# A change to a kernel

A Trainium2 kernel in raw Bass. Each change is traced through the code before it is run; then its result is given, and at the end why.

## The inputs

From the reference program:

~~~python
kernel_name = 'mk_seq_postln_d1_jaxref_r4_5dff55'
~~~

The reference program's inputs, by name, type and shape:

~~~text
L0_attn_x: float32 [4, 1024, 256]
L0_attn_in_proj_w: float32 [768, 256]
L0_attn_in_proj_b: float32 [768]
L0_attn_out_proj_w: float32 [256, 256]
L0_attn_out_proj_b: float32 [256]
L0_ffn_router_weight: float32 [16, 256]
L0_ffn_e_bias: float32 [16]
L0_ffn_gate_w: float32 [16, 128, 256]
L0_ffn_up_w: float32 [16, 128, 256]
L0_ffn_down_w: float32 [16, 256, 128]
L0_ffn_sh_gate_w: float32 [256, 256]
L0_ffn_sh_up_w: float32 [256, 256]
L0_ffn_sh_down_w: float32 [256, 256]
~~~

## The kernel

This version passes the check below. Parts that the changes do not touch are left out, as marked.

~~~python
import concourse.bass as bass
from concourse import mybir
from contextlib import ExitStack
F32 = mybir.dt.float32
F16 = mybir.dt.float16
ALU = mybir.AluOpType
ACT = mybir.ActivationFunctionType
AX = mybir.AxisListType
P = 128
B, S, D = 4, 1024, 256
T = B * S
H, HD = 16, 16
WIN = 64
NE, I, NSH, TOPK = 16, 128, 2, 4
NX = NE + NSH
EPS = 1e-5
CH = 512
NC = T // CH
NT = CH // P
KD = D // P
NH2 = S // CH
WSC = 64.0
BIG = 32768.0
HG = 4
NG = H // HG
NR = B * NG
VW = HG * (HD + 1)
MR = 112
# ... lines 29 to 35 left out
        for piece, (lo, hi) in enumerate([(0, min(w, CH)), (CH, w)]):
# ... lines 37 to 40 left out
UNITS = max_units()
NU = len(UNITS)
NEEDS = [0, next(u for u, (t, _, _, hi, _) in enumerate(UNITS) if t * P >= CH or hi > CH)]
SECOND = next(u for u, (t, *_) in enumerate(UNITS) if t * P >= CH)
TAIL = 5
def share(slot):
    cols = [(qc + 1) * CH - q0 for qc, _, q0 in SLOTS]
    lo, hi = (NU * sum(cols[:n]) // sum(cols) for n in (slot, slot + 1))
    return [((n - TAIL) % NU, n >= TAIL) for n in range(lo, hi)]
def settle(eng, sem):
    eng.sem_inc(sem, 1)
def wait(eng, sem, value):
    if not (isinstance(value, int) and value <= 0):
        eng.wait_ge(sem, value)
def rounds(eng, n, body):
    body(0, 0, 0)
    body(1, 1, 0)
    with eng.Fori(1, n // 2 - 1) as i:
        body(i * 2, 0, i)
        body(i * 2 + 1, 1, i)
    body(n - 2, 0, n // 2 - 1)
    body(n - 1, 1, n // 2 - 1, last=True)
def attention_moe(nc, x, xT, winT, bqkT, bvr, woutT, bout, rwT, ebias, gwT, uwT, dwT, sgT, suT, sdT, out):
    with ExitStack() as ctx:
        q_dram = nc.dram_tensor("q_dram", [2, B * D // 2, NH2, 2, CH], F16).ap()
        k_dram = nc.dram_tensor("k_dram", [2, B * D // 2, NH2, 2, CH], F16).ap()
        c_dram = nc.dram_tensor("c_dram", [NE, T], F32).ap()
        banks = [ctx.enter_context(nc.psum_tensor(f"bank{i}", [P, CH], F32)) for i in range(8)]
        def keep(name, shape, dt):
            return ctx.enter_context(nc.sbuf_tensor(name, shape, dt))
        def opener(where, prefix):
            def sb(name, shape, dt):
                return where.enter_context(nc.sbuf_tensor(prefix + name, shape, dt))
            def sems(names):
# ... lines 75 to 93 stand in the diff
    bqk = sb("bqk", [P, 4], F32)
    bqs = sb("bqs", [P, 4], F32)
    bv = sb("bv", [P, NG, HG * HD], F32)
    xf = [sb(f"xf{p}", [P, KD, CH], F32) for p in range(2)]
    xh = [sb(f"xh{p}", [P, KD, CH], F16) for p in range(2)]
# ... lines 99 to 227 stand in the diff
    mx = sb("mx", [P, 2, NH2, HG, NT], F32)
    mT = [sb(f"mT{half}", [HG * NT, P], F16) for half in range(NH2)]
# ... lines 230 to 241 stand in the diff
    LAST_OF = [max(u for u in range(NST) if u % 3 == n) for n in range(3)]
# ... lines 243 to 248 stand in the diff
    def split_of(w, n):
        return (w["g"][:, :, bass.ds(n, 1), :].squeeze(2), w["u"][:, :, bass.ds(n, 1), :].squeeze(2),
                w["d"][:, bass.ds(n, 1), :].squeeze(1))
# ... lines 252 to 257 stand in the diff
                        a = src[:, bass.ds(G * (2 * HD) + e * HD, HD), half].rearrange("s d i t -> s d (i t)")
                        to = dst[:, half, n * e:n * e + 2, :].rearrange("p i t -> p (i t)")
                        at = 64 * e + both_at
                        sp.dma_start(to[at:at + 2 * HD], a).then_inc(stacked[half][p], 16)
                        at = 64 * e + one_at
                        sp.dma_start(to[at:at + HD], a[0]).then_inc(stacked[half][p], 16)
            def load_raw(n, p):
                wait(sp, s["w_lo"], (n - 1) * 3)
# ... lines 266 to 269 left out
                else:
                    gs, us = (a[:, bass.ds(n - NSH, 1), :].squeeze(1).rearrange("(k p) i -> k p i", p=P)
                              for a in (gwT, uwT))
                    src = dwT[:, bass.ds(n - NSH, 1), :].squeeze(1)
                for kk in range(KD):
                    sp.dma_start(g[:, kk, :], gs[kk]).then_inc(raw_loaded[p], 16)
                    sp.dma_start(u[:, kk, :], us[kk]).then_inc(raw_loaded[p], 16)
                sp.dma_start(d, src).then_inc(raw_loaded[p], 16)
            def put_max(G, p, half):
# ... lines 279 to 290 stand in the diff
                put_max(G, p, 1)
                load_raw(G + NSH, p)
                if more:
                    sp.wait_ge(s["st_ready"], G * NST + FIRST * HG)
                    stack(G + 2, p, 0)
                if not last:
                    put_max(G + 1, 1 - p, 0)
                if more:
                    sp.wait_ge(s["st_ready"], G * NST + NST)
                    stack(G + 2, p, 1)
            rounds(sp, NR, body)
        @block.gpsimd
        def _(pool):
            pool.memset(idb[:], 0.0).then_inc(s["zeroed"], 1)
            pool.memset(tri[:], 0.0).then_inc(s["zeroed"], 1)
            pool.memset(triT[:], 0.0).then_inc(s["zeroed"], 1)
            pool.wait_ge(s["zeroed"], 3)
            pool.affine_select(out=idb[:], in_=idb[:], compare_op=ALU.not_equal, fill=BIG, base=0,
                               pattern=[[-1, P]], channel_multiplier=1).then_inc(s["tri_done"], 1)
            pool.affine_select(out=tri[:], in_=tri[:], compare_op=ALU.is_ge, fill=-BIG, base=0,
# ... lines 311 to 316 stand in the diff
                pool.tensor_copy(VG[p][:], v_all[:, bass.ds(G, 1), :, :].squeeze(1)).then_inc(s["v_copied"], 1)
            def body(G, p, k, last=False):
                if not last:
                    copy_v(G + 1, 1 - p)
            copy_v(0, 0)
            rounds(pool, NR, body)
        @block.tensor
        def _(pe):
            def scores(G, p, k, u):
                t, piece, lo, hi, heads = UNITS[u]
                bank = sbank[u % 3]
                for half in range(NH2):
                    if u == NEEDS[half]:
                        pe.wait_ge(stacked[half][p], k * 128 + 128)
                wait(pe, s["max_done"], G * NU + u - 2)
                for n, h in enumerate(heads):
                    at = n * (hi - lo)
                    m0, m1 = max(lo, P * t + WIN), hi
                    mm = pe.matmul(bank[:, at:at + hi - lo], QS[p][0:MR, t // NT, h, t % NT * P:t % NT * P + P],
                                   KS[p][0:MR, piece, h % 2, 0:hi - lo], start=True, stop=(m1 <= m0))
                    if m1 > m0:
                        mm = pe.matmul(bank[:, at + m0 - lo:at + hi - lo], idb[:],
                                       tri[:, m0 - P * t - WIN:m1 - P * t - WIN], start=False, stop=True)
                mm.then_inc(s["s_ready"], 1)
            def scoresT(G, p, k, i, h):
# ... lines 342 to 345 left out
                wait(pe, s["exp_done"], G * NST + (u - 2 if u >= 3 else LAST_OF[u] - NST + 1))
                q1 = (qc + 1) * CH
                m0, m1 = q0, min(q1, kt * P + WIN)
                bank = stbank[u % 3]
                mm = pe.matmul(bank[:, 0:q1 - q0], KS[p][0:MR + 1, kt // NT, h % 2, kt % NT * P:kt % NT * P + P],
                               QS[p][0:MR + 1, qc, h, q0 - qc * CH:CH], start=True, stop=(m1 <= m0))
                if m1 > m0:
                    at = m0 - (kt * P - WIN)
                    mm = pe.matmul(bank[:, 0:m1 - m0], idb[:], triT[:, at:at + m1 - m0], start=False, stop=True)
                mm.then_inc(s["st_ready"], 1)
            def weighted(G, p, i):
# ... lines 357 to 359 left out
                if kt == 0:
                    wait(pe, s["ot_done"], G * NH2 + qc)
                pe.wait_ge(s["exp_done"], G * NST + (i + 1) * HG)
                for h in range(HG):
                    mm = pe.matmul(otbank[32 * h:32 * h + HD + 1, q0 - qc * CH:CH], VG[p][:, kt, h:VW:HG],
                                   PT[(p + i) % 2][h][:, 0:(qc + 1) * CH - q0], start=(kt == 0),
                                   stop=(i in HALF), skip_group_check=True)
                mm.then_inc(s["pv_done"], 1)
            def maxT(G, half):
                pe.wait_ge(s["both_max"], G * NH2 + half + 1)
                if half:
                    pe.wait_ge(s["mT_done"], G * NH2 + 1)
                else:
                    wait(pe, s["o_done"], NH2 * G - 1)
                pe.transpose(aux[0:HG * NT, 0:P], mx[:, 0, half].rearrange("p h t -> p (h t)"), ident[:])\
                  .then_inc(s["mT_ready"], 1)
            def outT(G, qc):
                pe.wait_ge(s["ot_done"], G * NH2 + qc + 1)
                if qc and not (isinstance(G, int) and G == NR - 1):
                    pe.wait_ge(s["mT_done"], (G + 1) * NH2 + NH2)
                else:
                    wait(pe, s["o_done"], G * NH2 + qc)
# ... lines 382 to 390 stand in the diff
                def some_scores(units):
                    for u, ahead in units:
                        if not ahead:
                            scores(G, p, k, u)
                        elif not last:
                            scores(G + 1, 1 - p, k + p, u)
                for i in range(NSL):
                    rest = share(i)
                    for h in range(HG):
                        scoresT(G, p, k, i, h)
                        some_scores(rest[h:h + 1])
                    some_scores(rest[HG:])
                    if i:
                        weighted(G, p, i - 1)
                    if i == MAXT[1]:
                        maxT(G, 1)
                    if i == OTT[1] and not (isinstance(G, int) and G == 0):
                        outT(G - 1, 1)
                    if i == OTT[0]:
                        outT(G, 0)
                    if i == MAXT[0] and not last:
                        maxT(G + 1, 0)
                weighted(G, p, NSL - 1)
            rounds(pe, NR, body)
# ... lines 415 to 420 stand in the diff
                    act.mul(dst, src, WSC).then_inc(s["w_hi"], 1)
            def exp(G, p, i, h):
                qc, kt, q0 = SLOTS[i]
                u = i * HG + h
                act.wait_ge(s["st_ready"], G * NST + u + 1)
                if h == 0:
                    wait(act, s["pv_done"], G * NSL + i - 1)
                w = (qc + 1) * CH - q0
                act.activation(PT[(p + i) % 2][h][:, 0:w], stbank[u % 3][:, 0:w], ACT.Exp).then_inc(s["exp_done"], 1)
            def out_copy(G, qc):
                act.wait_ge(s["pv_done"], G * NSL + HALF[qc] + 1)
                wait(act, s["ott_ready"], G * NH2 + qc)
                act.copy(OTs[:], otbank[:]).then_inc(s["ot_done"], 1)
            def mT_copy(G, p, k, half):
                act.wait_ge(s["mT_ready"], G * NH2 + half + 1)
# ... lines 436 to 441 stand in the diff
            def body(G, p, k, last=False):
                for i in range(NSL):
                    for h in range(HG):
                        exp(G, p, i, h)
                    if i == 0 and not (isinstance(G, int) and G == 0):
                        out_copy(G - 1, NH2 - 1)
                    if i == HALF[0] + 1:
                        out_copy(G, 0)
                    if i == HALF[0]:
                        split_hi(G + NSH, p, k + 1)
                    if i == MAXT[1]:
                        mT_copy(G, p, k, 1)
                    if i == MAXT[0] and not last:
                        mT_copy(G + 1, 1 - p, k + p, 0)
            rounds(act, NR, body)
# ... lines 457 to 469 stand in the diff
                dve.wait_ge(s["s_ready"], G * NU + u + 1)
                if u in (0, SECOND):
                    wait(dve, s["mT_ready"], G * NH2 - 1 + (u == SECOND))
                dve.tensor_reduce(mx[:, piece, t // NT, heads[0]:heads[0] + n, t % NT],
                                  sbank[u % 3][:, 0:n * w].rearrange("p (h k) -> p h k", h=n),
                                  AX.X, ALU.max).then_inc(s["max_done"], 1)
            def both(G, half):
                dve.wait_ge(s["max_done"], G * NU + (NU if half else SECOND))
                a, b = (mx[:, n, half, :, 0 if half else NT - 1:NT] for n in range(2))
                dve.tensor_tensor(a, a, b, op=ALU.max).then_inc(s["both_max"], 1)
            def normal(G, qc):
# ... lines 481 to 483 left out
                dve.reciprocal(rec[:].unsqueeze(3), o[:, :, :, HD:HD + 1]).then_inc(s["rec_done"], 1)
                dve.wait_ge(s["rec_done"], n + 1)
                dst = o_all[:, qc, bass.ds(G, 1), :, :].squeeze(1)
                for j in range(NT):
                    mm = dve.tensor_tensor(dst[:, j, :].rearrange("p (h d) -> p h d", d=HD), o[:, j, :, 0:HD],
                                           rec[:, j, :].unsqueeze(2).to_broadcast([P, HG, HD]), op=ALU.mult)
                mm.then_inc(s["o_done"], 1)
            def split_lo(n, p):
                for i, (src, hi_, dst) in enumerate(zip(parts(raw[p]), split_of(wh, n), split_of(wl, n))):
# ... lines 493 to 500 stand in the diff
            def body(G, p, k, last=False):
                for i in range(NSL):
                    for u, ahead in share(i):
                        if not ahead:
                            smax(G, p, u)
                        elif not last:
                            smax(G + 1, 1 - p, u)
                    if i == MAXT[1]:
                        both(G, 1)
                    if i == OTT[1] and not (isinstance(G, int) and G == 0):
                        normal(G - 1, 1)
                    if i == OTT[0]:
                        normal(G, 0)
                    if i == MAXT[0] - 1 and not last:
                        both(G + 1, 0)
                    if i == HALF[0] + 1:
                        split_lo(G + NSH, p)
            rounds(dve, NR, body)
            normal(NR - 1, NH2 - 1)
def experts(nc, sb, sems, banks, ident, o_all, wh, wl, c_dram, x, woutT, bout, rwT, ebias, out):
    G, U, Y, X = banks[0:2], banks[2:4], banks[4:6], banks[6:8]
    NCB, NHB = 4, 3
# ... lines 523 to 534 left out
    zz, st, mv, ve, rstd = ([sb(f"{n}{w}", [P, *shape], F32) for w in range(2)] for n, shape in
# ... lines 536 to 555 left out
    s = sems("""w_loaded consts rw_hi rw_lo on_copied ont_ready ont_done xb_loaded xb_done y_ready z_done
# ... lines 557 to 559 left out
    c_loaded = list(sems(" ".join(f"c_loaded{i}" for i in range(NCB))).values())
# ... lines 561 to 567 left out
    with nc.Block() as block:
        @block.sync
        def _(sp):
            sp.dma_start(wo[:], woutT.rearrange("(k p) n -> p k n", p=P)).then_inc(s["w_loaded"], 16)
            sp.dma_start(rwf[:], rwT.rearrange("(k p) n -> p k n", p=P)).then_inc(s["w_loaded"], 16)
            sp.dma_start(bo[:], bout.partition_broadcast(P)).then_inc(s["w_loaded"], 16)
            sp.dma_start(eb[:], ebias.partition_broadcast(P)).then_inc(s["w_loaded"], 16)
            def load_x(c):
                wait(sp, s["z_done"], c * 2)
                sp.dma_start(xb[:], x[bass.ds(c * CH, CH), :].rearrange("(j p) n -> p j n", p=P))\
                  .then_inc(s["xb_loaded"], 16)
            def store_c(c):
                sp.wait_ge(s["cT_done"], c + 1)
                sp.dma_start(c_dram[:, bass.ds(c * CH, CH)], cT[:]).then_inc(s["cT_written"], 16)
            def load_c(t, e):
# ... lines 583 to 585 left out
                wait(sp, s["sc_done"], t * NE + e - NCB + 1)
                sp.dma_start(cb[e % NCB][:], c_dram[e, bass.ds(t * CH, CH)].partition_broadcast(P))\
                  .then_inc(c_loaded[e % NCB], 16)
            def body(t, first=False, last=False):
                for e in range(NE):
                    load_c(t, e)
                    if e == 8 and not first:
                        sp.wait_ge(s["out_ready"], t * NT)
                        sp.dma_start(out[bass.ds((t - 1) * CH, CH), :].rearrange("(j p) n -> p j n", p=P), oo[:])\
                          .then_inc(s["out_written"], 16)
                    if e == 4 and not last:
                        load_x2(t)
                    if e == NE - 1 and not last:
                        store_c(t + 1)
# ... lines 600 to 614 left out
        def _(pool):
# ... lines 616 to 618 left out
            pool.affine_select(out=tri[:], in_=tri[:], compare_op=ALU.is_gt, fill=0.0, base=0,
                               pattern=[[1, NE], [-1, NE]], channel_multiplier=0).then_inc(s["consts"], 1)
            pool.wait_ge(s["w_loaded"], 64)
            def add_bo(c):
                pool.wait_ge(s["xb_loaded"], c * 16 + 16)
                for j in range(NT):
                    last_ = pool.tensor_tensor(xb[:, j, :], xb[:, j, :], bo[:], op=ALU.add)
# ... lines 626 to 650 left out
        def _(pe):
            def step(c, what):
                if what == "ont":
                    pe.wait_ge(s["on_copied"], c + 1)
                    for k in range(KD):
                        wait(pe, s["x1_lo"], c * KD)
                        wait(pe, s["cT_done"], c)
                        for j in range(NT):
                            mm = pe.transpose(X[k][:, j * P:j * P + P], On[:, j, k * P:k * P + P], ident[:])
                        mm.then_inc(s["ont_ready"], 1)
                elif what == "y":
                    pe.wait_ge(s["ont_done"], c * KD + KD)
                    for j in range(NT):
                        for k in range(KD):
                            mm = pe.matmul(X[j // 2][:, (j % 2) * D:(j % 2) * D + D], OnT[:, k, j * P:j * P + P],
                                           wo[:, k, :], start=(k == 0), stop=(k == KD - 1))
                    mm.then_inc(s["y_ready"], 1)
                elif what == "x1t":
                    pe.wait_ge(s["x1_done"], c * NT + NT)
                    for k in range(KD):
                        for j in range(NT):
                            mm = pe.transpose(X[k][:, j * P:j * P + P], x1c[:, j, k * P:k * P + P], ident[:])
                        mm.then_inc(s["x1t_ready"], 1)
                elif what == "logits":
                    pe.wait_ge(s["x1_lo"], c * KD + KD)
                    for j in range(NT):
                        i = 0
                        for a, w in ((x1h, rwh), (x1l, rwh), (x1h, rwl)):
                            for k in range(KD):
                                mm = pe.matmul(X[0][:, j * NE:j * NE + NE], a[:, k, bass.ds(c * CH + j * P, P)],
# ... lines 681 to 714 left out
            def body(t, first=False, last=False):
                for n in range(NX):
                    up(t, n)
                    if n >= LAG:
                        down(t, n - LAG)
                    elif not first:
                        down(t - 1, NX - LAG + n)
                    if n in STEPS and not last:
                        step(t + 1, STEPS[n])
# ... lines 724 to 730 left out
        def _(act):
            act.wait_ge(s["w_loaded"], 64)
            act.mul(rwh[:], rwf[:], WSC).then_inc(s["rw_hi"], 1)
            def step(c, what):
                if what == "on":
                    wait(act, s["ont_ready"], c * KD)
                    for j in range(NT):
                        mm = act.copy(On[:, j, :].rearrange("p (g n) -> p g n", g=NG), kept(c)[:, :, j, :])
# ... lines 739 to 748 left out
                elif what == "logits":
                    act.wait_ge(s["lg_ready"], c + 1)
                    wait(act, s["c_done"], c)
                    act.activation(th[:].rearrange("p j e -> p (j e)"), X[0][:, 0:NT * NE], ACT.Tanh,
                                   scale=0.5 / WSC).then_inc(s["th_done"], 1)
# ... lines 754 to 769 left out
            def body(t, last=False):
                for n in range(NX):
                    silu(t, n)
                    high(t, n)
                    if n in STEPS and not last:
                        step(t + 1, STEPS[n])
# ... lines 776 to 780 left out
        def _(dve):
# ... lines 782 to 797 left out
            def step(c, what):
# ... lines 799 to 811 left out
                elif what == "x1t":
                    for k in range(KD):
                        dve.wait_ge(s["x1_hi"], c * KD + k + 1)
                        dve.tensor_tensor(x1l[:, k, bass.ds(c * CH, CH)], X[k][:], x1h[:, k, bass.ds(c * CH, CH)],
                                          op=ALU.subtract).then_inc(s["x1_lo"], 1)
# ... lines 817 to 819 left out
            def route(c, part):
# ... lines 821 to 858 left out
                else:
# ... lines 860 to 868 left out
                    wait(dve, s["cT_ready"], c)
                    dve.tensor_scalar(cw[:], vm[:], 2.5, None, op0=ALU.mult).then_inc(s["c_done"], 1)
                assert done[0] == (FROM + [0])[part + 1], done
            def gated(t, n):
                N = t * NX + n
                dve.wait_ge(s["silu_done"], N + 1)
                if n >= NSH:
                    e = n - NSH
                    dve.wait_ge(c_loaded[e % NCB], (t * (NE // NCB) + e // NCB) * 16 + 16)
                    dve.tensor_tensor(sg[n % 2][:], sg[n % 2][:], cb[e % NCB][:], op=ALU.mult).then_inc(s["sc_done"], 1)
                    dve.wait_ge(s["sc_done"], t * NE + e + 1)
                dve.wait_ge(s["u_ready"], N + 1)
                wait(dve, s["lo_done"], N - 1)
                wait(dve, s["hi_done"], N - 1)
                dve.scalar_tensor_tensor(hf[n % 2][:], U[n % 2][:], 1.0 / WSC, sg[n % 2][:],
                                         op0=ALU.mult, op1=ALU.mult).then_inc(s["h_done"], 1)
            def low(t, n):
                N = t * NX + n
                dve.wait_ge(s["hi_done"], N + 1)
                wait(dve, s["down_done"], N - NHB + 1)
                dve.tensor_tensor(hl[n % NHB][:], hf[n % 2][:], hh[n % NHB][:], op=ALU.subtract)\
                   .then_inc(s["lo_done"], 1)
            def residual(t):
                dve.wait_ge(s["down_done"], t * NX + NX)
                dve.wait_ge(s["x1_kept"], t + 1)
                for j in range(NT):
                    y = Y[j // 2][:, (j % 2) * D:(j % 2) * D + D].rearrange("p (g n) -> p g n", g=NG)
                    dve.scalar_tensor_tensor(zz[1][:, j, :].rearrange("p (g n) -> p g n", g=NG), y, 1.0 / WSC,
                                             kept(t)[:, :, j, :], op0=ALU.mult, op1=ALU.add).then_inc(s["z2_done"], 1)
            def finish(t, n):
                if n == LAG:
                    residual(t)
                elif n == LAG + 1:
                    variance(1, t, s["z2_done"], NT, s["stats2_done"], s["var2_done"])
                elif n == LAG + 3:
                    dve.wait_ge(s["rstd2_done"], t + 1)
                    wait(dve, s["out_written"], t * 16)
                    norm(1, oo, s["out_ready"])
            for what in STEPS.values():
# ... lines 908 to 917 stand in the diff
            with dve.Fori(1, NC - 1) as t:
                body(t)
            body(NC - 1, last=True)
            for n in range(NX):
                finish(NC - 1, n)
def halves_first(a):
    return a.reshape(B, NH2, CH, D).swapaxes(0, 1).reshape(T, D)
# ... lines 925 to 962 left out
~~~

## The check

Each version is built for the chip and then run in the instruction-level simulator with its race detector on. The run must end, and the outputs must be finite and agree with the reference within bounds. A version can fail by a data race, a semaphore race, a deadlock, NaN or inf, wrong values, a read of memory that it has not written, or a refusal by the build. The simulator fills memory that was never written with NaN and refuses most reads of bytes that still belong to an earlier tile.

## Change 1, to the kernel above

~~~diff
--- before.py
+++ after.py
@@ -75,19 +75,17 @@
                 return {n: where.enter_context(nc.semaphore(prefix + n)) for n in names.split()}
             return sb, sems
         ident = keep("ident", [P, P], F32)
+        with ExitStack() as st:
+            proj = projection_memory(opener(st, "p_")[0])
         o_all = keep("o_all", [P, NH2, NR, NT, HG * HD], F32)
         wh = {"g": keep("gh", [P, KD, NX, I], F16), "u": keep("uh", [P, KD, NX, I], F16), "d": keep("dh", [P, NX, D], F16)}
         wl = {"g": keep("gl", [P, KD, NX, I], F16), "u": keep("ul", [P, KD, NX, I], F16), "d": keep("dl", [P, NX, D], F16)}
-        with ExitStack() as att:
-            v_all = att.enter_context(nc.sbuf_tensor("v_all", [P, NR, S // P, VW], F32))
-            with ExitStack() as st:
-                projection(nc, *opener(st, "p_"), banks, ident, v_all, q_dram, k_dram, xT, winT, bqkT, bvr)
-            with ExitStack() as st:
-                attention(nc, *opener(st, "a_"), banks, ident, v_all, o_all, wh, wl, q_dram, k_dram,
-                          gwT, uwT, dwT, sgT, suT, sdT)
+        with ExitStack() as st:
+            attention(nc, st, banks, ident, proj, o_all, wh, wl, q_dram, k_dram, xT, winT, bqkT, bvr,
+                      gwT, uwT, dwT, sgT, suT, sdT)
         with ExitStack() as st:
             experts(nc, *opener(st, "e_"), banks, ident, o_all, wh, wl, c_dram, x, woutT, bout, rwT, ebias, out)
-def projection(nc, sb, sems, banks, ident, v_all, q_dram, k_dram, xT, winT, bqkT, bvr):
+def projection_memory(sb):
     stage = sb("stage", [P, KD, 3 * D], F32)
     winh = sb("winh", [P, KD, 3 * D], F16)
     winl = sb("winl", [P, KD, 3 * D], F16)
@@ -99,129 +97,17 @@
     xl = [sb(f"xl{p}", [P, KD, CH], F16) for p in range(2)]
     qkf = [sb(f"qkf{m}", [P, CH], F32) for m in range(4)]
     qk16 = [sb(f"qk16{p}", [P, 2, 4, CH], F16) for p in range(2)]
-    s = sems("""w_loaded b_loaded w_hi w_lo bias_done ident_zero ident_done ones_done x_loaded0 x_loaded1 x_hi
-        x_split proj_ready qk_f32 qk_hi qk_lo v_done qk_written0 qk_written1 settled""")
-    x_loaded = [s["x_loaded0"], s["x_loaded1"]]
-    qk_written = [s["qk_written0"], s["qk_written1"]]
-    NM = 6
-    with nc.Block() as block:
-        @block.sync
-        def _(sp):
-            def load_x(c, p):
-                sp.dma_start(xf[p][:], xT[:, bass.ds(c * CH, CH)].rearrange("(k p) t -> p k t", p=P))\
-                  .then_inc(x_loaded[p], 16)
-            load_x(0, 0)
-            for k in range(KD):
-                sp.dma_start(stage[:, k, :], winT.rearrange("(k p) n -> p k n", p=P)[:, k]).then_inc(s["w_loaded"], 16)
-            sp.dma_start(bqk[:], bqkT).then_inc(s["b_loaded"], 16)
-            sp.dma_start(bv[:].rearrange("p g n -> p (g n)"), bvr.partition_broadcast(P)).then_inc(s["b_loaded"], 16)
-            load_x(1, 1)
-            def body(c, p, k, last=False):
-                if not (isinstance(c, int) and c >= NC - 2):
-                    sp.wait_ge(s["x_split"], c + 1)
-                    load_x(c + 2, p)
-                sp.wait_ge(s["qk_lo"], c * 4 + 4)
-                settle(sp, s["settled"])
-                for part in range(2):
-                    for m in range(4):
-                        dst = (q_dram, k_dram)[m // 2][part, bass.ds(k * (D // 2) + (m % 2) * HD * HG, HD * HG), p]
-                        sp.dma_start(dst, qk16[p][:, part, m, :])\
-                          .then_inc(qk_written[p], 16)
-            rounds(sp, NC, body)
-            for p in range(2):
-                sp.wait_ge(qk_written[p], 128 * (NC // 2))
-        @block.gpsimd
-        def _(pool):
-            pool.memset(ident[:], 0.0).then_inc(s["ident_zero"], 1)
-            pool.memset(v_all[:, :, :, HG * HD:VW], 1.0).then_inc(s["ones_done"], 1)
-            pool.wait_ge(s["ident_zero"], 1)
-            pool.affine_select(out=ident[:], in_=ident[:], compare_op=ALU.not_equal, fill=1.0, base=0,
-                               pattern=[[-1, P]], channel_multiplier=1).then_inc(s["ident_done"], 1)
-            def split_x(c, p):
-                pool.wait_ge(s["x_hi"], c + 1)
-                settle(pool, s["settled"])
-                pool.tensor_tensor(xl[p][:], xf[p][:], xh[p][:], op=ALU.subtract).then_inc(s["x_split"], 1)
-            def body(c, p, k, last=False):
-                if not last:
-                    split_x(c + 1, 1 - p)
-                for m in range(4):
-                    pool.wait_ge(s["qk_hi"], c * 4 + m + 1)
-                    pool.tensor_tensor(qk16[p][:, 1, m, :], qkf[m][:], qk16[p][:, 0, m, :], op=ALU.subtract)\
-                        .then_inc(s["qk_lo"], 1)
-            split_x(0, 0)
-            rounds(pool, NC, body)
-        @block.tensor
-        def _(pe):
-            pe.wait_ge(s["w_lo"], 1)
-            def body(c, p, k, last=False):
-                pe.wait_ge(s["x_split"], c + 1)
-                for m in range(NM):
-                    bank = banks[m]
-                    if m < 4:
-                        wait(pe, s["qk_f32"], c * 4 - 4 + m + 1)
-                    else:
-                        wait(pe, s["v_done"], c * NT - NT + 2 * (m - 3))
-                    for half in range(1 if m < 4 else 2):
-                        n = 0
-                        for w, xx in ((winh, xh[p]), (winh, xl[p]), (winl, xh[p])):
-                            for kk in range(KD):
-                                if m < 4:
-                                    mm = pe.matmul(bank[:], w[:, kk, m * P:m * P + P], xx[:, kk, :],
-                                                   start=(n == 0), stop=(n == 5))
-                                else:
-                                    lo = (2 * (m - 4) + half) * P
-                                    mm = pe.matmul(bank[:, half * D:half * D + D], xx[:, kk, lo:lo + P],
-                                                   w[:, kk, 2 * D:3 * D], start=(n == 0), stop=(n == 5))
-                                n += 1
-                    mm.then_inc(s["proj_ready"], 1)
-            rounds(pe, NC, body)
-        @block.scalar
-        def _(act):
-            def hi_x(c, p, k):
-                act.wait_ge(x_loaded[p], k * 16 + 16)
-                wait(act, s["proj_ready"], (c - 1) * NM)
-                act.copy(xh[p][:], xf[p][:]).then_inc(s["x_hi"], 1)
-            act.wait_ge(s["w_loaded"], 16 * KD)
-            act.mul(winh[:], stage[:], WSC).then_inc(s["w_hi"], 1)
-            hi_x(0, 0, 0)
-            act.wait_ge(s["b_loaded"], 32)
-            act.mul(bqs[:, 0:2], bqk[:, 0:2], HD ** -0.5).then_inc(s["bias_done"], 1)
-            act.copy(bqs[:, 2:4], bqk[:, 2:4]).then_inc(s["bias_done"], 1)
-            act.wait_ge(s["bias_done"], 2)
-            def body(c, p, k, last=False):
-                if not last:
-                    hi_x(c + 1, 1 - p, k + p)
-                for m in range(4):
-                    act.wait_ge(s["proj_ready"], c * NM + m + 1)
-                    wait(act, s["qk_lo"], c * 4 - 4 + m + 1)
-                    scale = (HD ** -0.5 if m < 2 else 1.0) / WSC
-                    act.activation(qkf[m][:], banks[m][:], ACT.Identity, bias=bqs[:, m:m + 1], scale=scale)\
-                       .then_inc(s["qk_f32"], 1)
-            rounds(act, NC, body)
-        @block.vector
-        def _(dve):
-            dve.wait_ge(s["w_hi"], 1)
-            dve.scalar_tensor_tensor(winl[:], stage[:], WSC, winh[:], op0=ALU.mult, op1=ALU.subtract)\
-               .then_inc(s["w_lo"], 1)
-            dve.wait_ge(s["b_loaded"], 32)
-            def body(c, p, k, last=False):
-                for m in range(4):
-                    dve.wait_ge(s["qk_f32"], c * 4 + m + 1)
-                    if m == 0:
-                        wait(dve, qk_written[p], k * 128)
-                    dve.tensor_copy(qk16[p][:, 0, m, :], qkf[m][:]).then_inc(s["qk_hi"], 1)
-                for j in range(NT):
-                    dve.wait_ge(s["proj_ready"], c * NM + 5 + j // 2)
-                    dve.scalar_tensor_tensor(v_all[:, bass.ds(k * NG, NG), p * NT + j, 0:HG * HD],
-                                             banks[4 + j // 2][:, (j % 2) * D:(j % 2) * D + D]
-                                             .rearrange("p (g n) -> p g n", g=NG), 1.0 / WSC, bv[:],
-                                             op0=ALU.mult, op1=ALU.add).then_inc(s["v_done"], 1)
-            rounds(dve, NC, body)
-def attention(nc, sb, sems, banks, ident, v_all, o_all, wh, wl, q_dram, k_dram, gwT, uwT, dwT, sgT, suT, sdT):
+    return xf, xh, xl, qkf, qk16, stage, winh, winl, bqk, bqs, bv
+def attention(nc, ctx, banks, ident, proj, o_all, wh, wl, q_dram, k_dram, xT, winT, bqkT, bvr, gwT,
+              uwT, dwT, sgT, suT, sdT):
+    def sb(name, shape, dt):
+        return ctx.enter_context(nc.sbuf_tensor(name, shape, dt))
+    def sems(names, prefix="a_"):
+        return {n: ctx.enter_context(nc.semaphore(prefix + n)) for n in names.split()}
+    v_all = sb("v_all", [P, NR, S // P, VW], F32)
     QS = [sb(f"QS{p}", [P, NH2, HG, CH], F16) for p in range(2)]
     KS = [sb(f"KS{p}", [P, NH2, HG // 2, CH], F16) for p in range(2)]
     VG = [sb(f"VG{p}", [P, S // P, VW], F32) for p in range(2)]
-    PT = [[sb(f"PT{p}{h}", [P, CH], F32) for h in range(HG)] for p in range(2)]
     idb = sb("idb", [P, P], F16)
     tri = sb("tri", [P, P], F16)
     triT = sb("triT", [P, P], F16)
@@ -230,12 +116,22 @@
     OTs = sb("OTs", [P, CH], F32)
     rec = sb("rec", [P, NT, HG], F32)
     raw = [sb(f"raw{p}", [P, 2 * KD * I + D], F32) for p in range(2)]
+    xf, xh, xl, qkf, qk16, stage, winh, winl, bqk, bqs, bv = proj
+    PT = [[sb(f"PT{p}{h}", [P, CH], F32) for h in range(HG)] for p in range(2)]
+    j = sems("""w_loaded b_loaded w_hi w_lo bias_done ident_zero ident_done ones_done x_loaded0 x_loaded1 x_hi
+        x_split proj_ready qk_f32 qk_hi qk_lo v_done qk_written0 qk_written1 """, "p_")
+    x_loaded = [j["x_loaded0"], j["x_loaded1"]]
+    qk_written = [j["qk_written0"], j["qk_written1"]]
     s = sems("""zeroed stack_zero tri_done stack_const otb_zero stacked00 stacked01 stacked10 stacked11 negmax00 negmax01 negmax10 negmax11 v_copied s_ready
         max_done both_max mT_ready mT_done st_ready exp_done pv_done ot_done ott_ready rec_done o_done
         raw_loaded0 raw_loaded1 w_hi w_lo settled""")
     stacked = [[s[f"stacked{half}{p}"] for p in range(2)] for half in range(NH2)]
     negmax = [[s[f"negmax{half}{p}"] for p in range(2)] for half in range(NH2)]
     raw_loaded = [s["raw_loaded0"], s["raw_loaded1"]]
+    NM = 6
+    pbank = [banks[3 + m % 2] for m in range(4)] + banks[5:7]
+    FIRST_S = [[range(*((NU - TAIL) * (n * NM + m + d) // (2 * NM) for d in range(2))) for m in range(NM)]
+               for n in range(2)]
     sbank, stbank, otbank, aux = banks[0:3], banks[3:6], banks[6], banks[7]
     NRAW = 2 * KD + 1
     NST = NSL * HG
@@ -243,6 +139,8 @@
     HALF = [max(i for i, sl in enumerate(SLOTS) if sl[0] == qc) for qc in range(NH2)]
     FIRST = 1 + max(i for i, (qc, kt, _) in enumerate(SLOTS) if qc == 0 or kt < CH // P)
     MAXT, OTT = [FIRST, 1], [HALF[0] + 3, 2]
+    def first_scores(c, m):
+        return FIRST_S[c - NC + 2][m] if isinstance(c, int) and c >= NC - 2 else ()
     def parts(w):
         return (w[:, 0:KD * I].rearrange("p (k i) -> p k i", k=KD),
                 w[:, KD * I:2 * KD * I].rearrange("p (k i) -> p k i", k=KD), w[:, 2 * KD * I:])
@@ -252,6 +150,23 @@
     with nc.Block() as block:
         @block.sync
         def _(sp):
+            def load_x(c, p):
+                sp.dma_start(xf[p][:], xT[:, bass.ds(c * CH, CH)].rearrange("(k p) t -> p k t", p=P))\
+                  .then_inc(x_loaded[p], 16)
+            load_x(0, 0)
+            for k in range(KD):
+                sp.dma_start(stage[:, k, :], winT.rearrange("(k p) n -> p k n", p=P)[:, k]).then_inc(j["w_loaded"], 16)
+            sp.dma_start(bqk[:], bqkT).then_inc(j["b_loaded"], 16)
+            sp.dma_start(bv[:].rearrange("p g n -> p (g n)"), bvr.partition_broadcast(P)).then_inc(j["b_loaded"], 16)
+            load_x(1, 1)
+            def project(c, p, k, last=False):
+                sp.wait_ge(j["qk_lo"], c * 4 + 4)
+                settle(sp, s["settled"])
+                for part in range(2):
+                    for m in range(4):
+                        dst = (q_dram, k_dram)[m // 2][part, bass.ds(k * (D // 2) + (m % 2) * HD * HG, HD * HG), p]
+                        sp.dma_start(dst, qk16[p][:, part, m, :])\
+                          .then_inc(qk_written[p], 16)
             def stack(G, p, half):
                 for e in range(2):
                     for dst, src, n, both_at, one_at in ((QS[p], q_dram, HG // 2, 0, 2 * HD), (KS[p], k_dram, 0, HD, 0)):
@@ -279,12 +194,24 @@
                 sp.wait_ge(s["mT_done"], G * NH2 + half + 1)
                 sp.dma_start(QS[p][MR:MR + 1, half, :, :].rearrange("o h t -> o (h t)"), mT[half][:])\
                   .then_inc(negmax[half][p], 16)
+            project(0, 0, 0)
+            project(1, 1, 0)
+            for p in range(2):
+                sp.wait_ge(qk_written[p], 128)
             sp.wait_ge(s["stack_const"], 4)
-            for G in range(2):
-                for half in range(NH2):
-                    stack(G, G, half)
+            stack(0, 0, 0)
+            with sp.Fori(1, NC // 2 - 1) as i:
+                project(i * 2, 0, i)
+                project(i * 2 + 1, 1, i)
             for n in range(NSH):
                 load_raw(n, n)
+            stack(0, 0, 1)
+            project(NC - 2, 0, NC // 2 - 1)
+            project(NC - 1, 1, NC // 2 - 1, last=True)
+            for p in range(2):
+                sp.wait_ge(qk_written[p], 128 * (NC // 2))
+            for half in range(NH2):
+                stack(1, 1, half)
             put_max(0, 0, 0)
             def body(G, p, k, last=False):
                 more = not (isinstance(G, int) and G >= NR - 2)
@@ -311,6 +238,32 @@
                                pattern=[[-1, P]], channel_multiplier=1).then_inc(s["tri_done"], 1)
             pool.affine_select(out=triT[:], in_=triT[:], compare_op=ALU.is_ge, fill=-BIG, base=0,
                                pattern=[[1, P]], channel_multiplier=-1).then_inc(s["tri_done"], 1)
+            pool.memset(ident[:], 0.0).then_inc(j["ident_zero"], 1)
+            pool.memset(v_all[:, :, :, HG * HD:VW], 1.0).then_inc(j["ones_done"], 1)
+            pool.wait_ge(j["ident_zero"], 1)
+            pool.affine_select(out=ident[:], in_=ident[:], compare_op=ALU.not_equal, fill=1.0, base=0,
+                               pattern=[[-1, P]], channel_multiplier=1).then_inc(j["ident_done"], 1)
+            for a in (QS[1], KS[1]):
+                pool.memset(a[:], 0.0).then_inc(s["stack_zero"], 1)
+            def split_x(c, p):
+                pool.wait_ge(j["x_hi"], c + 1)
+                settle(pool, s["settled"])
+                pool.tensor_tensor(xl[p][:], xf[p][:], xh[p][:], op=ALU.subtract).then_inc(j["x_split"], 1)
+            def project(c, p, k, last=False):
+                if not last:
+                    split_x(c + 1, 1 - p)
+                for m in range(4):
+                    pool.wait_ge(j["qk_hi"], c * 4 + m + 1)
+                    pool.tensor_tensor(qk16[p][:, 1, m, :], qkf[m][:], qk16[p][:, 0, m, :], op=ALU.subtract)\
+                        .then_inc(j["qk_lo"], 1)
+            split_x(0, 0)
+            project(0, 0, 0)
+            project(1, 1, 0)
+            with pool.Fori(1, NC // 2 - 1) as i:
+                project(i * 2, 0, i)
+                project(i * 2 + 1, 1, i)
+            project(NC - 2, 0, NC // 2 - 1)
+            project(NC - 1, 1, NC // 2 - 1, last=True)
             def copy_v(G, p):
                 wait(pool, s["pv_done"], (G - 1) * NSL)
                 settle(pool, s["settled"])
@@ -382,9 +335,40 @@
                 for j in range(NT):
                     mm = pe.transpose(aux[:, j * P:j * P + P], OTs[:, j * P:j * P + P], ident[:])
                 mm.then_inc(s["ott_ready"], 1)
+            def project(c, p, k, last=False):
+                pe.wait_ge(j["x_split"], c + 1)
+                for m in range(NM):
+                    bank = pbank[m]
+                    if m < 4:
+                        wait(pe, j["qk_f32"], c * 4 + m - 1)
+                    else:
+                        wait(pe, j["v_done"], c * NT - NT + 2 * (m - 3))
+                    for half in range(1 if m < 4 else 2):
+                        n = 0
+                        for w, xx in ((winh, xh[p]), (winh, xl[p]), (winl, xh[p])):
+                            for kk in range(KD):
+                                if m < 4:
+                                    mm = pe.matmul(bank[:], w[:, kk, m * P:m * P + P], xx[:, kk, :],
+                                                   start=(n == 0), stop=(n == 5))
+                                else:
+                                    lo = (2 * (m - 4) + half) * P
+                                    mm = pe.matmul(bank[:, half * D:half * D + D], xx[:, kk, lo:lo + P],
+                                                   w[:, kk, 2 * D:3 * D], start=(n == 0), stop=(n == 5))
+                                n += 1
+                    mm.then_inc(j["proj_ready"], 1)
+                    for u in first_scores(c, m):
+                        scores(0, 0, 0, u)
+            pe.wait_ge(j["w_lo"], 1)
             pe.wait_ge(s["tri_done"], 3)
-            for u in range(NU - TAIL):
-                scores(0, 0, 0, u)
+            project(0, 0, 0)
+            project(1, 1, 0)
+            with pe.Fori(1, NC // 2 - 1) as i:
+                project(i * 2, 0, i)
+                project(i * 2 + 1, 1, i)
+            project(NC - 2, 0, NC // 2 - 1)
+            project(NC - 1, 1, NC // 2 - 1, last=True)
+            pe.wait_ge(j["qk_f32"], NC * 4)
+            pe.wait_ge(j["v_done"], NC * NT)
             maxT(0, 0)
             pe.wait_ge(s["otb_zero"], 1)
             def body(G, p, k, last=False):
@@ -415,6 +399,39 @@
             outT(NR - 1, 1)
         @block.scalar
         def _(act):
+            def load_x(c, p):
+                act.wait_ge(j["x_split"], c - 1)
+                act.dma_start(xf[p][:], xT[:, bass.ds(c * CH, CH)].rearrange("(k p) t -> p k t", p=P))\
+                   .then_inc(x_loaded[p], 16)
+            def hi_x(c, p, k):
+                act.wait_ge(x_loaded[p], k * 16 + 16)
+                wait(act, j["proj_ready"], (c - 1) * NM)
+                act.copy(xh[p][:], xf[p][:]).then_inc(j["x_hi"], 1)
+            act.wait_ge(j["w_loaded"], 16 * KD)
+            act.mul(winh[:], stage[:], WSC).then_inc(j["w_hi"], 1)
+            hi_x(0, 0, 0)
+            act.wait_ge(j["b_loaded"], 32)
+            act.mul(bqs[:, 0:2], bqk[:, 0:2], HD ** -0.5).then_inc(j["bias_done"], 1)
+            act.copy(bqs[:, 2:4], bqk[:, 2:4]).then_inc(j["bias_done"], 1)
+            act.wait_ge(j["bias_done"], 2)
+            def project(c, p, k, last=False):
+                if not (isinstance(c, int) and c >= NC - 2):
+                    load_x(c + 2, p)
+                if not last:
+                    hi_x(c + 1, 1 - p, k + p)
+                for m in range(4):
+                    act.wait_ge(j["proj_ready"], c * NM + m + 1)
+                    wait(act, j["qk_lo"], c * 4 - 4 + m + 1)
+                    scale = (HD ** -0.5 if m < 2 else 1.0) / WSC
+                    act.activation(qkf[m][:], pbank[m][:], ACT.Identity, bias=bqs[:, m:m + 1], scale=scale)\
+                       .then_inc(j["qk_f32"], 1)
+            project(0, 0, 0)
+            project(1, 1, 0)
+            with act.Fori(1, NC // 2 - 1) as i:
+                project(i * 2, 0, i)
+                project(i * 2 + 1, 1, i)
+            project(NC - 2, 0, NC // 2 - 1)
+            project(NC - 1, 1, NC // 2 - 1, last=True)
             def split_hi(n, p, k):
                 act.wait_ge(raw_loaded[p], (k + 1) * 16 * NRAW)
                 for src, dst in zip(parts(raw[p]), split_of(wh, n)):
@@ -436,6 +453,10 @@
                 if not (isinstance(G, int) and G == 0):
                     act.wait_ge(negmax[half][1 - p], (k + p) * 16)
                 act.mul(mT[half][:], aux[0:HG * NT, 0:P], -1.0).then_inc(s["mT_done"], 1)
+            act.wait_ge(j["qk_lo"], NC * 4)
+            act.wait_ge(j["proj_ready"], NC * NM)
+            for p in range(2):
+                act.wait_ge(qk_written[p], 128 * (NC // 2))
             for n in range(NSH):
                 split_hi(n, n, 0)
             mT_copy(0, 0, 0, 0)
@@ -457,13 +478,15 @@
             out_copy(NR - 1, NH2 - 1)
         @block.vector
         def _(dve):
-            for a in (*QS, *KS):
-                last_ = dve.memset(a[:], 0.0)
-            last_.then_inc(s["stack_zero"], 1)
-            dve.wait_ge(s["stack_zero"], 1)
+            for a in (QS[0], KS[0]):
+                dve.memset(a[:], 0.0).then_inc(s["stack_zero"], 1)
+            dve.wait_ge(j["w_hi"], 1)
+            dve.scalar_tensor_tensor(winl[:], stage[:], WSC, winh[:], op0=ALU.mult, op1=ALU.subtract)\
+               .then_inc(j["w_lo"], 1)
+            dve.wait_ge(j["b_loaded"], 32)
+            dve.wait_ge(s["stack_zero"], 4)
             for a in KS:
                 dve.memset(a[96:P], 1.0).then_inc(s["stack_const"], 2)
-            dve.memset(otbank[:], 0.0).then_inc(s["otb_zero"], 1)
             def smax(G, p, u):
                 t, piece, lo, hi, heads = UNITS[u]
                 n, w = len(heads), hi - lo
@@ -493,8 +516,30 @@
                     dve.wait_ge(s["w_hi"], 3 * n + i + 1)
                     dve.scalar_tensor_tensor(dst, src, WSC, hi_, op0=ALU.mult, op1=ALU.subtract)\
                        .then_inc(s["w_lo"], 1)
-            for u in range(NU - TAIL):
-                smax(0, 0, u)
+            def project(c, p, k, last=False):
+                for m in range(NM):
+                    if m < 4:
+                        dve.wait_ge(j["qk_f32"], c * 4 + m + 1)
+                        if m == 0:
+                            wait(dve, qk_written[p], k * 128)
+                        dve.tensor_copy(qk16[p][:, 0, m, :], qkf[m][:]).then_inc(j["qk_hi"], 1)
+                    else:
+                        dve.wait_ge(j["proj_ready"], c * NM + m + 1)
+                        for n in range(2):
+                            dve.scalar_tensor_tensor(v_all[:, bass.ds(k * NG, NG), p * NT + 2 * (m - 4) + n, 0:HG * HD],
+                                                     pbank[m][:, n * D:n * D + D].rearrange("p (g n) -> p g n", g=NG),
+                                                     1.0 / WSC, bv[:], op0=ALU.mult, op1=ALU.add)\
+                               .then_inc(j["v_done"], 1)
+                    for u in first_scores(c, m):
+                        smax(0, 0, u)
+            project(0, 0, 0)
+            project(1, 1, 0)
+            with dve.Fori(1, NC // 2 - 1) as i:
+                project(i * 2, 0, i)
+                project(i * 2 + 1, 1, i)
+            project(NC - 2, 0, NC // 2 - 1)
+            project(NC - 1, 1, NC // 2 - 1, last=True)
+            dve.memset(otbank[:], 0.0).then_inc(s["otb_zero"], 1)
             both(0, 0)
             for n in range(NSH):
                 split_lo(n, n)
@@ -908,10 +953,10 @@
                 step(0, what)
             def body(t, first=False, last=False):
                 for n in range(NX):
+                    if not first:
+                        finish(t - 1, n)
                     gated(t, n)
                     low(t, n)
-                    if not first:
-                        finish(t - 1, n)
                     if n in STEPS and not last:
                         step(t + 1, STEPS[n])
             body(0, first=True)
~~~

### Trace

1. Hunks in order.
- Top level: `projection_memory` allocates the `p_` tensors inside an ExitStack that closes before `o_all`, `wh` and `wl` are allocated, so the bytes are shared. `projection` and `attention` become one block.
- `attention`: unprefixed names, semaphores `j` ("p_") and `s` ("a_"), `pbank` = banks 3,4,3,4,5,6, `FIRST_S`.
- sync: projection stores, `stack(0,0,0)` early, x loads past the first two removed.
- gpsimd: `ident`, the ones of `v_all`, `QS[1]`/`KS[1]` memsets, x split, `qk_lo`.
- tensor: `project` with scores mixed in. scalar: `load_x`, `project`, extra waits before `split_hi`. vector: half of the memsets, `project` with `smax`, `otbank` memset moved.
- experts: `finish(t - 1, n)` goes before `gated(t, n)`.

2. Layout of the shared bytes, from the end of `ident`. stage 6144, winh and winl 3072 each (to 12288), bqk/bqs/bv about 1056 (to about 13344), xf 8192 (21536), xh 4096 (25632), xl 4096 (29728), qkf 8192 (37920), qk16 16384 (54304). Over them: `o_all` 2·16·4·64·4 = 32768, gh to 41984, uh to 51200, dh to 60416. `wl` and all attention tensors lie above. So only DVE's `o_all` writes and ScalarE's `wh` writes can hurt the projection. The total is about 175 KiB, below the roughly 208 KiB that the Trainium skill's SBUF page gives as usable.

3. Can `split_hi(0, 0, 0)` overwrite live data? gh, uh and dh cover part of qkf and all of qk16. Before it: `act.wait_ge(j["qk_lo"], NC * 4)` = 32, so GpSimd's last qkf read and qk16 write are over, and through `qk_hi` so are DVE's copies; `proj_ready` ≥ 48; and `qk_written[p]` ≥ 512 = 4 chunks × 8 DMAs × 16, so the stores have read qk16. Closed by those three waits.

4. Can `normal(0, 0)` overwrite live x, weights or `qkf[0]`? It follows `ott_ready`, from PE, after `ot_done`, from ScalarE, which had passed step 3's waits. `bv` is read by DVE itself, in the v writes whose `v_done` 32 PE waits for before it gives `ott_ready`. Closed.

5. PSUM banks of the projection. Bank 3 is used by m=0 and m=2. For m=0 PE waits `qk_f32` ≥ 4c−1, which is m=2 of the chunk before. For m=2 it waits 4c+1, m=0 of this chunk. Bank 4: 4c and 4c+2. At c=0 the values are −1, 0, 1, 2, and the first two are skipped correctly. Banks 5 and 6: `v_done` ≥ 4c−2 and 4c, the two evacuations of m=4 and of m=5. Scores use banks 0 to 2, which are separate. `scoresT` and `weighted` use 3 to 6 after `qk_f32` ≥ 32 and `v_done` ≥ 32. DVE's memset of `otbank` (bank 6) follows its own wait for `proj_ready` 48, and PE waits `otb_zero`. No collision.

6. x buffers. `load_x(c + 2)` on ScalarE waits `x_split` ≥ c+1. GpSimd's split waited `x_hi`, so both readers of `xf[p]` are done. c=0: waits 1, loads chunk 2; loop trip i=1 loads 4 and 5; i=2 loads 6 and 7; c=6,7 load nothing. `x_loaded[p]` reaches 16 from SP and cannot rise before the consumer of those 16 has finished. hi_x(7) waits 64 on p=1 and `proj_ready` 36, which is chunk 5. `xl` follows `x_hi`, hence the same PE wait. Sound, and SP's removed wait is replaced.

7. DRAM and stacks. `stack(0, 0, 0)` and `stack(0, 0, 1)` read batch 0, chunks 0 and 1. SP waits `qk_written[p]` ≥ 128 right after issuing exactly 8 DMAs per p, so no later store can fill the count. Later projections write rows from 128 on. `stack(1, ...)` comes after 512. DVE's reuse of qk16 waits k·128, and SP issues the next store on that p only after the new `qk_lo`, so that count is exact too.

8. Do the constant rows come before the stacks? `stack_zero` gets 2 from DVE and 2 from GpSimd; DVE waits 4, then sets rows 96 to 127 of both KS and gives `stack_const` 4, which SP waits for. `KS[1]`'s GpSimd zeros cannot land over the ones. Closed.

9. Score order. `FIRST_S` cuts 0..NU−TAIL into 12 contiguous ranges, c=6 then c=7, used at the same (c, m) on PE and DVE. In loop trips c is no int and the range is empty. PE raises `proj_ready` for m before the scores of m, so ScalarE can give `qk_f32` and DVE can reach `smax` for m. ScalarE's `qk_lo` wait concerns the previous chunk. Scores unit u waits `max_done` ≥ u−2, the bank's last reader. `stacked[1][0]` comes from a stack issued before SP blocks on `qk_lo` 28. Could DVE wait on PE while PE waits on DVE? Each m is finished in the same order on both; no cycle appears.

10. `ident_done` and `ones_done` are never waited for, and the block boundary that covered them is gone. `ident` is written by GpSimd before `split_x`; PE waits `x_split` for every chunk before `maxT`. The skill calls GpSimd's queue strict FIFO, but its GPSIMD page warns that cores do not hold each other between instructions. Each instruction's completion needs all eight cores, though, and each core takes the instructions in order, so `x_split`'s completion implies that every core finished `ident`. The same chain returns to GpSimd through `proj_ready`, `qk_f32` and `qk_hi`, which it waits for; this covers the ones of `v_all` before `copy_v`.

11. Is `copy_v(0, 0)` ordered with DVE's v writes? No `v_done` wait stands on GpSimd. It has waited `qk_hi` ≥ 32, raised by DVE at c=7, m=3, after the v writes of chunks 0 to 6. G=0 and G=1 read batch 0, chunks 0 and 1. From G=2 on, `pv_done` ≥ (G−1)·NSL follows PE's `v_done` 32, which covers chunk 7. The missing wait is harmless.

12. Names: `j` is a dict in `attention`. `outT` and `normal` bind their own local `j`, while the `project` functions bind none. Semaphores: 20 + 31, under the 256 on the core, of which some are reserved. Scalar-queue DMA is HWDGE and legal; GpSimd touches SBUF only. The `p_` handles are used after their context closes; the printed code shows no check against it, only address reuse, which steps 3 and 4 order.

13. The start of attention. SP: `load_raw` has no wait at n=0,1; `put_max(0,0,0)` waits `mT_done` 1, from ScalarE after `split_hi`, which needs `raw_loaded` issued earlier. ScalarE's `qk_written` wait needs SP's project(7), which needs only `qk_lo` 32. No cycle.

14. Experts. `residual(t-1)` at n=LAG now precedes `gated(t, LAG)`. It needs `down(t-1, NX-1)`, which PE issues at n=LAG−1 after `up(t, LAG-1)`. That needs U bank releases by earlier `gated` calls, already done. SP's out store at e=8 benefits from an earlier `out_ready`. The producer of `rstd2_done` is left out; the printed ScalarE body shows no call for it beside `silu`, `high` and `step`.

15. Weighing. No certain fault was found. The riskiest new access is ScalarE's `wh` write over qkf and qk16, closed by `act.wait_ge(qk_written[p], 128 * (NC // 2))` with the `qk_lo` and `proj_ready` waits. What remains open is the use of released handles and the unseen `rstd2_done` producer. The forecast is a pass.

Verdict before the run: it passes the check (chance of passing: 82 in 100).

### Result

The version passed the check.

## Why change 1 passed

A near version failed with a data race:

~~~text
RaceCondition: Single-core race (core 0)
WRITE(gh) without proper synchronization with prior op READ(p_qkf1) which is Pool instruction #54, but this WRITE is only synchronized with Pool instructions through #52.
Prior Instruction I-600 :  PL TensorTensor wait:S[p_qk_hi]>=30 out=[dt.float16@p_qk161_set+2560:[[4096, 128], [1, 512]]] in=[dt.float32@p_qkf1_set:[[512, 128], [1, 512]], dt.float16@p_qk161_set+512:[[4096, 128], [1, 512]]] op=AluOpType.subtract  update:S[p_qk_lo]++1
[cut]
~~~

From that version to this one:

~~~diff
--- before.py
+++ after.py
@@ -161,7 +161,4 @@
             load_x(1, 1)
             def project(c, p, k, last=False):
-                if not (isinstance(c, int) and c >= NC - 2):
-                    sp.wait_ge(j["x_split"], c + 1)
-                    load_x(c + 2, p)
                 sp.wait_ge(j["qk_lo"], c * 4 + 4)
                 settle(sp, s["settled"])
@@ -403,4 +400,8 @@
         @block.scalar
         def _(act):
+            def load_x(c, p):
+                act.wait_ge(j["x_split"], c - 1)
+                act.dma_start(xf[p][:], xT[:, bass.ds(c * CH, CH)].rearrange("(k p) t -> p k t", p=P))\
+                   .then_inc(x_loaded[p], 16)
             def hi_x(c, p, k):
                 act.wait_ge(x_loaded[p], k * 16 + 16)
@@ -415,4 +416,6 @@
             act.wait_ge(j["bias_done"], 2)
             def project(c, p, k, last=False):
+                if not (isinstance(c, int) and c >= NC - 2):
+                    load_x(c + 2, p)
                 if not last:
                     hi_x(c + 1, 1 - p, k + p)
@@ -451,4 +454,8 @@
                     act.wait_ge(negmax[half][1 - p], (k + p) * 16)
                 act.mul(mT[half][:], aux[0:HG * NT, 0:P], -1.0).then_inc(s["mT_done"], 1)
+            act.wait_ge(j["qk_lo"], NC * 4)
+            act.wait_ge(j["proj_ready"], NC * NM)
+            for p in range(2):
+                act.wait_ge(qk_written[p], 128 * (NC // 2))
             for n in range(NSH):
                 split_hi(n, n, 0)
~~~

The risk is byte reuse. The `p_` tensors are released before `o_all` and `wh` are allocated, so by the declared sizes `gh` lies over part of `qkf` and `qk16`, and projection and attention now share one block.

Before these waits, ScalarE's last word on GpSimd's subtractions is `wait(act, j["qk_lo"], c * 4 - 4 + m + 1)`, which at c=7, m=3 is 28: chunk 6 finished, chunk 7 not covered. The near version's message fits. Its GpSimd read of `p_qkf1` waits `p_qk_hi` >= 30 (c=7, m=1) and gives the 30th `qk_lo`. It is Pool #54, while the write of `gh` is ordered only through #52, the 28th.

This version adds `act.wait_ge(j["qk_lo"], NC * 4)`, that is 32, before `split_hi`. `proj_ready` >= 48 and `qk_written[p]` >= 512 cover PE's reads and the stores' reads of `qk16`. The deciding rule, from the message, is that a write must be synchronized with an earlier read of the same bytes, even under another tensor name. Waits on ScalarE precede its `wh` writes. DVE's `o_all` writes follow through `dve.wait_ge(s["w_hi"], 3 * n + i + 1)` in `split_lo`, called before the first `normal`.

The trace in hindsight. The forecast was right. Step 3 decided it, naming the three waits the near version lacked. Step 12 is false at "Semaphores: 20 + 31": the `p_` list has 19 names, so 19 + 31. Step 4 rests on `normal`'s left-out lines for `ott_ready`; the printed `w_hi` wait in `split_lo` closes the same question for x, the weights and `qkf[0]`. The pass settles, for build and simulator, both doubts of step 15: using the handles after release, and the unseen producer of `rstd2_done`. It settles nothing about the chip, which was not run.

To carry over. When two phases whose tensors share bytes are merged into one block, list each old reader and writer of those bytes and check that the first new writer waits for its final count, itself or through an engine that has waited for it, here 32, not the 28 left over from the loop's own waits.
